# A change to a kernel

A Trainium2 kernel in Tile for eight cores. Each change is traced through the code before it is run; then its result is given, and at the end why.

## The inputs

From the reference program:

~~~python
kernel_name = 'mk_decoder_postln_d1_seqx_r8_80e7e4'
~~~

The reference program's inputs, by name, type and shape, before any split over the cores:

~~~text
x: bfloat16 [4, 256, 512]
ctx_4096: bfloat16 [4, 1601, 512]
L0_attn_w_qkv: bfloat16 [512, 6144]
L0_attn_w_o: bfloat16 [4096, 512]
L0_xattn_Wq: bfloat16 [1536, 512]
L0_xattn_Wk: bfloat16 [384, 512]
L0_xattn_Wv: bfloat16 [384, 512]
L0_xattn_Wo: bfloat16 [512, 1536]
L0_ffn_lora_A: bfloat16 [8, 16, 512]
L0_ffn_lora_B: bfloat16 [8, 512, 16]
L0_ffn_W: bfloat16 [512, 512]
L0_ffn_bias: bfloat16 [512]
L0_ffn_lora_weights: bfloat16 [8]
~~~

## The kernel

This version passes the check below.

~~~python
import numpy as np
import ml_dtypes
from concourse import mybir, bass
from concourse.libnrt import PhysicalAddress, logical_to_physical_core_id, get_dma_mask_from_physical
BF = mybir.dt.bfloat16
F32 = mybir.dt.float32
AF = mybir.ActivationFunctionType
OP = mybir.AluOpType
AX = mybir.AxisListType
POOL = mybir.EngineType.Pool
PAIR = ("core_a", "core_b")
GROUPS = [list(range(8))]
EPS = 1e-5
def input_shard_spec():
    return {
        "x": (PAIR, None, None),
        "ctx_4096": (PAIR, None, None),
        "L0_attn_w_o": ("hbm", None),
        "L0_xattn_Wq": ("hbm", None),
        "L0_xattn_Wk": ("hbm", None),
        "L0_xattn_Wv": ("hbm", None),
        "L0_xattn_Wo": (None, "hbm"),
    }
def _bf(a):
    return np.ascontiguousarray(a).astype(ml_dtypes.bfloat16)
def _tables():
    i = np.arange(128)
    eye = np.eye(128)
    mask = np.where(i[None, :] <= i[:, None], 0.0, -30000.0)
    tri = np.where(i[:, None] <= i[None, :], 1.0, 0.0)
    cst = np.concatenate([eye, -eye, tri, mask], axis=1)
    sel = np.zeros((2, 128, 2, 256))
    for hf in range(2):
        for t in range(2):
            c = 128 if t == hf else 0
            sel[hf, :, t, c:c + 128] = eye
    inv = 1.0 / 10000.0 ** (np.arange(0, 128, 2, dtype=np.float32) / 128)
    fr = np.arange(256, dtype=np.float32)[None, :] * np.concatenate([inv, inv])[:, None]
    trig = _bf(np.concatenate([np.cos(fr), np.where(i[:, None] < 64, 1.0, -1.0) * np.sin(fr)], axis=1))
    return _bf(cst), _bf(sel), trig
def kernel(tc, ins, outs):
    nc = tc.nc
    out = outs[0]
    cst_np, sel_np, trig_np = _tables()
    cst_d = nc.inline_tensor(cst_np, name="cst_tab")
    sel_d = nc.inline_tensor(sel_np, name="sel_tab")
    trig_d = nc.inline_tensor(trig_np, name="trig_tab")
    TE, V, S, G, SP = nc.tensor, nc.vector, nc.scalar, nc.gpsimd, nc.sync
    with (
        tc.sbuf_pool(name="cs", bufs=1) as cs,
        tc.sbuf_pool(name="wk", bufs=3) as wk,
        tc.psum_pool(name="pa", bufs=2) as pa,
        tc.psum_pool(name="pb", bufs=4) as pb,
    ):
        def bank(shape=(128, 512), dt=F32):
            return pb.tile(list(shape), dt, name="bank", tag="bank")
        def wide():
            return pa.tile([128, 2, 512], F32, name="wide", tag="wide")
        recv1 = cs.tile([128, 2, 512], BF, name="recv1")
        recv2 = cs.tile([128, 512], BF, name="recv2")
        fin = cs.tile([128, 8, 512], BF, name="fin")
        pid = SP.partition_id()
        hf = pid % 2
        xs = cs.tile([128, 2, 512], BF, name="xs")
        SP.dma_start(out=xs[:], in_=ins["x"][0].rearrange("(t p) d -> p t d", p=128))
        cst = cs.tile([128, 512], BF, name="cst")
        idt = cs.tile([128, 128], BF, name="idt")
        S.dma_start(out=idt[:], in_=cst_d[:, 0:128])
        ident = idt[:]
        negid, tri, mask = (cst[:, i * 128:(i + 1) * 128] for i in range(1, 4))
        trig = cs.tile([128, 512], BF, name="trig")
        warm = cs.tile([128, 512], BF, name="warm")
        V.memset(warm[:], 0.0)
        wp = bank()
        for i in range(6):
            TE.matmul(wp[:], lhsT=warm[:, 0:128], rhs=warm[:], start=True, stop=True)
        wqkv = ins["L0_attn_w_qkv"].rearrange("(k p) c -> p k c", p=128)
        wk_s = cs.tile([128, 4, 512], BF, name="wk_s")
        SP.dma_start(out=wk_s[:], in_=wqkv[:, :, bass.ds(hf * 512 + 4096, 512)])
        SP.dma_start(out=cst[:], in_=cst_d[:, :])
        SP.dma_start(out=trig[:], in_=trig_d[:, :])
        wq_s = [cs.tile([128, 4, 512], BF, name=f"wq_s{g}") for g in range(4)]
        wv_s = cs.tile([128, 4, 512], BF, name="wv_s")
        SP.dma_start(out=wq_s[0][:], in_=wqkv[:, :, bass.ds(hf * 2048, 512)])
        SP.dma_start(out=wv_s[:], in_=wqkv[:, :, bass.ds(hf * 512 + 5120, 512)])
        for g in range(1, 4):
            SP.dma_start(out=wq_s[g][:], in_=wqkv[:, :, bass.ds(hf * 2048 + g * 512, 512)])
        wo_s = cs.tile([128, 16, 512], BF, name="wo_s")
        wo_v = ins["L0_attn_w_o"].rearrange("(h p) c -> p h c", p=128)
        for g in range(2):
            SP.dma_start(out=wo_s[:, 8 * g:8 * g + 8, :], in_=wo_v[:, 8 * g:8 * g + 8, :])
        ctx = ins["ctx_4096"]
        wkT = cs.tile([128, 4, 192], BF, name="wkT")
        wvT = cs.tile([128, 4, 192], BF, name="wvT")
        wqT = cs.tile([128, 4, 768], BF, name="wqT")
        woT = cs.tile([128, 6, 512], BF, name="woT")
        SP.dma_start_transpose(out=wkT[:], in_=ins["L0_xattn_Wk"][:, :])
        SP.dma_start_transpose(out=wvT[:], in_=ins["L0_xattn_Wv"][:, :])
        ctxTl = cs.tile([128, 4, 16], BF, name="ctxTl")
        SP.dma_start_transpose(out=ctxTl[:], in_=ctx[0, 1585:1601])
        for c0, c1 in ((0, 512), (512, 1024), (1024, 1600)):
            t = cs.tile([128, 4, c1 - c0], BF, name=f"ctx_{c0}")
            SP.dma_start_transpose(out=t[:], in_=ctx[0, c0:c1])
            if c0 == 0:
                cparts = []
            cparts.append((c0, c1, t))
        SP.dma_start_transpose(out=wqT[:], in_=ins["L0_xattn_Wq"][:, :])
        SP.dma_start_transpose(out=woT[:], in_=ins["L0_xattn_Wo"][:, :])
        sel = cs.tile([128, 2, 256], BF, name="sel")
        SP.dma_start(out=sel[:], in_=sel_d[bass.ds(hf, 1)].rearrange("a p t c -> p (a t) c"))
        wf = cs.tile([128, 4, 512], BF, name="wf")
        SP.dma_start(out=wf[:], in_=ins["L0_ffn_W"].rearrange("(t p) d -> p t d", p=128))
        la = cs.tile([128, 512], BF, name="la")
        SP.dma_start(out=la[:], in_=ins["L0_ffn_lora_A"].rearrange("n r d -> (n r) d"))
        lb = cs.tile([128, 4, 8, 16], BF, name="lb")
        lbv = ins["L0_ffn_lora_B"].rearrange("n (t p) r -> t p n r", p=128)
        for t in range(4):
            SP.dma_start(out=lb[:, t], in_=lbv[t])
        bias = cs.tile([1, 512], BF, name="bias")
        SP.dma_start(out=bias[:], in_=ins["L0_ffn_bias"][None, :])
        lwt = cs.tile([1, 8], BF, name="lwt")
        SP.dma_start(out=lwt[:], in_=ins["L0_ffn_lora_weights"][None, :])
        ones = cs.tile([1, 128], BF, name="ones")
        V.memset(ones[:], 1.0)
        KT = cs.tile([97, 2, 1857], BF, name="KT")
        G.memset(KT[96:97], 1.0)
        VX = cs.tile([128, 15, 2, 97], BF, name="VX")
        G.memset(VX[:, :, :, 96:97], 1.0)
        xT = cs.tile([128, 4, 256], BF, name="xT")
        p = bank((128, 4, 256), BF)
        for k in range(4):
            for t in range(2):
                TE.transpose(p[:, k, t * 128:(t + 1) * 128], xs[:, t, k * 128:(k + 1) * 128], ident)
        V.tensor_copy(xT[:, 0:2, :], p[:, 0:2, :])
        S.copy(xT[:, 2:4, :], p[:, 2:4, :])
        cosb = trig[:, 0:256][:, None, :].to_broadcast([128, 2, 256])
        sinb = trig[:, 256:512][:, None, :].to_broadcast([128, 2, 256])
        trib = tri[:, None, None, :].to_broadcast([128, 2, 2, 128])
        kr = cs.tile([128, 4, 256], BF, name="kr")
        qr = cs.tile([128, 16, 256], BF, name="qr")
        vs = cs.tile([128, 2, 4, 129], BF, name="vs")
        G.memset(vs[:, :, :, 128:129], 1.0)
        yT = cs.tile([128, 16, 2, 128], BF, name="yT")
        rcs = cs.tile([128, 16, 2], F32, name="rcs")
        ascale = float(128 ** -0.5)
        live = {}
        def proj(w, c0, dst):
            p = bank((128, 2, 256))
            for i in range(2):
                for k in range(4):
                    TE.matmul(p[:, i, :], lhsT=w[:, k, c0 + i * 128:c0 + (i + 1) * 128], rhs=xT[:, k, :], start=(k == 0), stop=(k == 3))
            q = wk.tile([128, 2, 256], BF, name="q_sb")
            S.copy(q[:], p[:])
            t1 = wk.tile([128, 2, 256], BF, name="t1")
            G.tensor_mul(t1[:], q[:], cosb)
            t2 = wk.tile([128, 2, 256], BF, name="t2")
            V.tensor_mul(t2[0:64], q[64:128], sinb[64:128])
            V.tensor_mul(t2[64:128], q[0:64], sinb[0:64])
            V.tensor_add(dst, t1[:], t2[:])
        def vproj(t):
            p = bank()
            for k in range(4):
                TE.matmul(p[:], lhsT=xT[:, k, t * 128:(t + 1) * 128], rhs=wv_s[:, k, :], start=(k == 0), stop=(k == 3))
            S.copy(vs[:, t, :, 0:128], p[:].rearrange("p (a d) -> p a d", a=4))
        def scores(pr_):
            h0, j = 2 * pr_, pr_ // 2
            s = wide()
            qv = qr[:, h0:h0 + 2, :].rearrange("p h (t q) -> p t h q", t=2)
            TE.matmul(s[:, 0, :], lhsT=kr[:, j, 0:128], rhs=qv, start=True, stop=True)
            TE.matmul(s[:, 1, 0:256], lhsT=kr[:, j, 128:256], rhs=qr[:, h0:h0 + 2, 128:256], start=True, stop=True)
            sf = s[:].rearrange("p a b -> p (a b)")
            pt = wk.tile([128, 3, 2, 128], BF, name="pt")
            S.activation(pt[:].rearrange("p a h q -> p (a h q)"), sf[:, 0:768], AF.Exp, scale=ascale)
            V.tensor_mul(pt[:, 0:3:2], pt[:, 0:3:2], trib)
            live["s", pr_] = pt
        def values(pr_):
            h0, j = 2 * pr_, pr_ // 2
            pt = live.pop(("s", pr_))
            yn = wk.tile([128, 2, 2, 128], BF, name="yn")
            for i in range(2):
                y = bank((128, 2, 129))
                TE.matmul(y[:, 0, :], lhsT=pt[:, 0, i, :], rhs=vs[:, 0, j, :], start=True, stop=True)
                TE.matmul(y[:, 1, :], lhsT=pt[:, 1, i, :], rhs=vs[:, 0, j, :], start=True, stop=False)
                TE.matmul(y[:, 1, :], lhsT=pt[:, 2, i, :], rhs=vs[:, 1, j, :], start=False, stop=True)
                rc = rcs[:, h0 + i, :]
                V.reciprocal(rc, y[:, :, 128])
                V.tensor_mul(yn[:, i], y[:, :, 0:128], rc[:, :, None].to_broadcast([128, 2, 128]))
            live["y", pr_] = yn
        def flip(pr_):
            yn = live.pop(("y", pr_))
            p = bank((128, 2, 2, 128), BF)
            for i in range(2):
                for t in range(2):
                    TE.transpose(p[:, i, t, :], yn[:, i, t, :], ident)
            S.copy(yT[:, 2 * pr_:2 * pr_ + 2], p[:])
        def exact_self():
            for pr_ in range(8):
                h0, j = 2 * pr_, pr_ // 2
                s = wide()
                for i in range(2):
                    h = h0 + i
                    TE.matmul(s[:, i, 0:128], lhsT=qr[:, h, 0:128], rhs=kr[:, j, 0:128], start=True, stop=False)
                    TE.matmul(s[:, i, 0:128], lhsT=ident, rhs=mask, start=False, stop=True)
                    TE.matmul(s[:, i, 128:384], lhsT=qr[:, h, 128:256], rhs=kr[:, j, :], start=True, stop=False)
                    TE.matmul(s[:, i, 256:384], lhsT=ident, rhs=mask, start=False, stop=True)
                mx = wk.tile([128, 2, 2], F32, name="mx")
                V.reduce_max(mx[:, 0, :], s[:, :, 0:128], axis=AX.X)
                V.reduce_max(mx[:, 1, :], s[:, :, 128:384], axis=AX.X)
                nm = wk.tile([128, 2, 2], F32, name="nm")
                V.tensor_scalar(nm[:], mx[:], -ascale, None, op0=OP.mult)
                pr = wk.tile([128, 2, 384], BF, name="pr")
                sm = wk.tile([128, 2, 2], F32, name="sm")
                for i in range(2):
                    S.activation(pr[:, i, 0:128], s[:, i, 0:128], AF.Exp, bias=nm[:, 0, i:i + 1], scale=ascale, accum_out=sm[:, 0, i:i + 1])
                    S.activation(pr[:, i, 128:384], s[:, i, 128:384], AF.Exp, bias=nm[:, 1, i:i + 1], scale=ascale, accum_out=sm[:, 1, i:i + 1])
                rc = wk.tile([128, 2, 2], F32, name="rc")
                V.reciprocal(rc[:], sm[:])
                pts = wk.tile([128, 2, 384], BF, name="pts")
                for i in range(2):
                    V.tensor_scalar(pr[:, i, 0:128], pr[:, i, 0:128], rc[:, 0, i:i + 1], None, op0=OP.mult)
                    V.tensor_scalar(pr[:, i, 128:384], pr[:, i, 128:384], rc[:, 1, i:i + 1], None, op0=OP.mult)
                    q = bank((128, 3, 128), BF)
                    for c in range(3):
                        TE.transpose(q[:, c, :], pr[:, i, c * 128:(c + 1) * 128], ident)
                    V.tensor_copy(pts[:, i], q[:].rearrange("p c q -> p (c q)"))
                yp = bank((128, 2, 256))
                for i in range(2):
                    TE.matmul(yp[:, i, :], lhsT=vs[:, 0, j, 0:128], rhs=pts[:, i, 0:256], start=True, stop=False)
                    TE.matmul(yp[:, i, 128:256], lhsT=vs[:, 1, j, 0:128], rhs=pts[:, i, 256:384], start=False, stop=True)
                S.copy(yT[:, h0:h0 + 2], yp[:].rearrange("p h (t q) -> p h t q", t=2))
        ENG = [mybir.EngineType.PE, mybir.EngineType.Activation, mybir.EngineType.DVE, mybir.EngineType.Pool, mybir.EngineType.SP]
        def flag(vals, n, lo, hi):
            g = wk.tile([128, n], F32, name="fl_g")
            V.tensor_scalar(g[:], vals, lo, None, op0=OP.is_ge)
            V.scalar_tensor_tensor(g[:], vals, hi, g[:], op0=OP.is_le, op1=OP.mult)
            c = wk.tile([128, 1], F32, name="fl_c")
            V.reduce_sum(c[:], g[:], axis=AX.X)
            p = bank((128, 1))
            TE.matmul(p[0:1, :], lhsT=c[:], rhs=onec[:], start=True, stop=True)
            f = cs.tile([1, 1], mybir.dt.int32, name="fl_%d" % len(live.setdefault("flags", [])))
            live["flags"].append(f)
            V.tensor_scalar(f[:], p[0:1, :], -1.0, float(128 * n), op0=OP.mult, op1=OP.add)
            return f
        onec = cs.tile([128, 1], F32, name="onec")
        V.memset(onec[:], 1.0)
        def k_proj(src, n, c0, kv):
            p = bank()
            for k in range(4):
                TE.matmul(p[0:96, 0:n], lhsT=wkT[:, k, kv * 96:(kv + 1) * 96], rhs=src[:, k, :], start=(k == 0), stop=(k == 3))
            S.copy(KT[0:96, kv, c0:c0 + n], p[0:96, 0:n])
        def v_proj(src, n, st):
            p = bank()
            for k in range(4):
                TE.matmul(p[0:n, 0:192], lhsT=src[:, k, :], rhs=wvT[:, k, :], start=(k == 0), stop=(k == 3))
            V.tensor_copy(VX[0:n, st, :, 0:96], p[0:n, 0:192].rearrange("p (a d) -> p a d", a=2))
        fill = []
        for c0, c1, t in cparts:
            w = min(512, c1 - c0)
            for kv in range(2):
                fill.append(lambda t=t, w=w, c0=c0, kv=kv: k_proj(t[:, :, 0:w], w, c0, kv))
            for i in range(w // 128):
                fill.append(lambda t=t, i=i, c0=c0: v_proj(t[:, :, i * 128:(i + 1) * 128], 128, c0 // 128 + i))
        last = cs.tile([128, 4, 65], BF, name="ctx_last")
        V.tensor_copy(last[:, :, 0:64], cparts[2][2][:, :, 512:576])
        V.tensor_copy(last[:, :, 64:65], ctxTl[:, :, 15:16])
        for kv in range(2):
            fill.append(lambda kv=kv: k_proj(last[:], 65, 1536, kv))
        fill.append(lambda: v_proj(last[:], 65, 12))
        def filler(n):
            for _ in range(n):
                if fill:
                    fill.pop(0)()
        def qproj(p):
            proj(wq_s[p // 2], (p % 2) * 256, qr[:, 2 * p:2 * p + 2, :])
        proj(wk_s, 0, kr[:, 0:2, :])
        qproj(0)
        proj(wk_s, 256, kr[:, 2:4, :])
        qproj(1)
        vproj(0)
        vproj(1)
        for p in range(8):
            scores(p)
            if p + 2 < 8:
                qproj(p + 2)
            else:
                filler(2)
            if p >= 1:
                values(p - 1)
            if p >= 2:
                flip(p - 2)
        filler(2)
        values(7)
        flip(6)
        bad1 = flag(rcs[:].rearrange("p h t -> p (h t)"), 32, 1e-30, 1e20)
        filler(2)
        flip(7)
        filler(4)
        nbad = nc.values_load(bad1[0:1, 0:1], engines=ENG, min_val=0, max_val=4096)
        with tc.If(nbad > 0):
            exact_self()
        with tc.collective(replica_groups=GROUPS, shared_outs=[recv1[:], recv2[:], fin[:]], sems=4) as cc:
            def send(dst, src, sem, to_root=False):
                for arm in tc.SwitchCoreId([POOL], n=128):
                    me = arm.logical % 8
                    base = arm.logical - me
                    ps = arm.pa.phys
                    pd = logical_to_physical_core_id(base + (0 if to_root else me ^ 1), arm.node_id_4)
                    pp = PhysicalAddress.from_phys(pd)
                    cc.remote_dma(
                        dst(me), src, remote_sem=cc.sems[sem], pid=pp.pnc, routing_id=pp.rid,
                        dma_engine_mask=get_dma_mask_from_physical(ps, pd),
                    )
            z1 = []
            for t in range(2):
                p = bank()
                for h in range(16):
                    TE.matmul(p[:], lhsT=yT[:, h, t, :], rhs=wo_s[:, h, :], start=(h == 0), stop=(h == 15))
                snd1 = cs.tile([128, 512], BF, name=f"snd1_{t}")
                V.tensor_copy(snd1[:], p[:])
                z1.append(p)
                send(lambda me: recv1[:, t, :], snd1[:], t)
                cc.wait_inc(cc.sems[t], 16, acquire=[recv1[:, t, :]])
            filler(100)
            lwp = bank((128, 8))
            TE.matmul(lwp[:], lhsT=ones[:], rhs=lwt[:], start=True, stop=True)
            lws = cs.tile([128, 8], F32, name="lws")
            V.tensor_scalar(lws[:], lwp[:], 2.0, None, op0=OP.mult)
            lbs = cs.tile([128, 4, 8, 16], BF, name="lbs")
            for t in range(4):
                V.tensor_mul(lbs[:, t], lb[:, t], lws[:, :, None].to_broadcast([128, 8, 16]))
            lbT = cs.tile([128, 512], BF, name="lbT")
            p = bank((128, 512), BF)
            for t in range(4):
                TE.transpose(p[:, t * 128:(t + 1) * 128], lbs[:, t].rearrange("p n r -> p (n r)"), ident)
            V.tensor_copy(lbT[:], p[:])
            weT = cs.tile([128, 4, 512], BF, name="weT")
            for k in range(4):
                p = bank()
                TE.matmul(p[:], lhsT=la[:, k * 128:(k + 1) * 128], rhs=lbT[:], start=True, stop=False)
                for t in range(4):
                    TE.matmul(p[:, t * 128:(t + 1) * 128], lhsT=wf[:, t, k * 128:(k + 1) * 128], rhs=ident, start=False, stop=(t == 3))
                S.copy(weT[:, k, :], p[:])
            def layernorm(dst, z):
                st = wk.tile([128, 6], F32, name="lnst")
                V.bn_stats(st[:], z)
                ag = wk.tile([128, 2], F32, name="lnag")
                V.bn_aggr(ag[:], st[:])
                rs = wk.tile([128, 1], F32, name="lnrs")
                V.tensor_scalar(rs[:], ag[:, 1:2], EPS, None, op0=OP.add)
                G.tensor_tensor(rs[:], rs[:], mhalf[:], op=OP.pow)
                V.tensor_scalar(dst, z, ag[:, 0:1], rs[:], op0=OP.subtract, op1=OP.mult)
            mhalf = cs.tile([128, 1], F32, name="mhalf")
            V.memset(mhalf[:], -0.5)
            x1 = cs.tile([128, 2, 512], BF, name="x1")
            for t in range(2):
                TE.matmul(z1[t][:], lhsT=ident, rhs=xs[:, t, :], start=False, stop=False, skip_group_check=True)
                TE.matmul(z1[t][:], lhsT=ident, rhs=recv1[:, t, :], start=False, stop=True, skip_group_check=True)
                layernorm(x1[:, t, :], z1[t][:])
            x1T = cs.tile([128, 4, 256], BF, name="x1T")
            for kk in range(2):
                p = bank((128, 2, 256))
                for k in range(2):
                    for t in range(2):
                        TE.matmul(p[:, k, :], lhsT=x1[:, t, (2 * kk + k) * 128:(2 * kk + k + 1) * 128], rhs=sel[:, t, :], start=(t == 0), stop=(t == 1))
                S.copy(x1T[:, 2 * kk:2 * kk + 2, :], p[:])
            QT = cs.tile([97, 2, 8, 128], BF, name="QT")
            for h in range(0, 8, 2):
                p = bank((128, 2, 256))
                for i in range(2):
                    for k in range(4):
                        TE.matmul(p[0:96, i, :], lhsT=wqT[:, k, (h + i) * 96:(h + i + 1) * 96], rhs=x1T[:, k, :], start=(k == 0), stop=(k == 3))
                S.copy(QT[0:96, :, h:h + 2, :], p[0:96].rearrange("p h (t q) -> p t h q", t=2))
            for kv in range(2):
                k_proj(x1T, 256, 1601, kv)
            for t in range(2):
                v_proj(x1T[:, :, t * 128:(t + 1) * 128], 128, 13 + t)
            xscale = float(96 ** -0.5)
            tiles = [(st * 128, 128) for st in range(12)] + [(1536, 65), (1601, 128), (1729, 128)]
            def max_pass(qt, kv):
                mx2 = wk.tile([128, 4, 2], F32, name="mx2")
                for h in range(4):
                    for c, (c0, n) in enumerate(((0, 1024), (1024, 833))):
                        s = wide()
                        sf = s[:].rearrange("p a b -> p (a b)")
                        for o in range(0, n, 512):
                            w = min(512, n - o)
                            TE.matmul(sf[:, o:o + w], lhsT=QT[0:96, qt, 4 * kv + h, :], rhs=KT[0:96, kv, c0 + o:c0 + o + w], start=True, stop=True)
                        V.reduce_max(mx2[:, h, c:c + 1], sf[:, 0:n], axis=AX.X)
                m = wk.tile([128, 4], BF, name="mxb")
                V.reduce_max(m[:], mx2[:], axis=AX.X)
                p = bank()
                for h in range(4):
                    TE.matmul(p[96:97, h * 128:(h + 1) * 128], lhsT=m[:, h:h + 1], rhs=negid, start=True, stop=True, tile_position=(0, 96))
                V.tensor_copy(QT[96:97, qt, 4 * kv:4 * kv + 4, :], p[96:97, :].rearrange("p (h q) -> p h q", h=4))
            OT = cs.tile([128, 2, 6, 128], BF, name="OT")
            def main_pass(qt, kv):
                acc = bank((128, 4, 97))
                for st, (c0, n) in enumerate(tiles):
                    p = bank()
                    TE.matmul(p[0:n, :], lhsT=KT[:, kv, c0:c0 + n], rhs=QT[:, qt, 4 * kv:4 * kv + 4, :], start=True, stop=True)
                    e = wk.tile([128, 4, 128], BF, name="pexp")
                    S.activation(e[0:n], p[0:n, :].rearrange("p (h q) -> p h q", h=4), AF.Exp, scale=xscale)
                    for h in range(4):
                        TE.matmul(acc[:, h, :], lhsT=e[0:n, h, :], rhs=VX[0:n, st, kv, :], start=(st == 0 and h == 0), stop=(st == 14), skip_group_check=True)
                rc = wk.tile([128, 4], F32, name="xrc")
                V.reciprocal(rc[:], acc[:, :, 96])
                o = wk.tile([128, 4, 96], BF, name="xo")
                V.tensor_mul(o[:], acc[:, :, 0:96], rc[:, :, None].to_broadcast([128, 4, 96]))
                of = o[:].rearrange("p h d -> p (h d)")
                p = bank((128, 3, 128), BF)
                for c in range(3):
                    TE.transpose(p[:, c, :], of[:, c * 128:(c + 1) * 128], ident)
                V.tensor_copy(OT[:, qt, 3 * kv:3 * kv + 3, :], p[:])
            snd2 = cs.tile([128, 512], BF, name="snd2")
            max_pass(0, 0)
            max_pass(0, 1)
            main_pass(0, 0)
            max_pass(1, 0)
            main_pass(0, 1)
            p = bank()
            for c in range(6):
                TE.matmul(p[:], lhsT=OT[:, 0, c, :], rhs=woT[:, c, :], start=(c == 0), stop=(c == 5))
            V.tensor_copy(snd2[:], p[:])
            send(lambda me: recv2[:], snd2[:], 2)
            cc.wait_inc(cc.sems[2], 16, acquire=[recv2[:]])
            max_pass(1, 1)
            main_pass(1, 0)
            main_pass(1, 1)
            z2 = bank()
            for t in range(2):
                TE.matmul(z2[:], lhsT=sel[:, t, 128:256], rhs=x1[:, t, :], start=(t == 0), stop=False)
            TE.matmul(z2[:], lhsT=ident, rhs=recv2[:], start=False, stop=False)
            for c in range(6):
                TE.matmul(z2[:], lhsT=OT[:, 1, c, :], rhs=woT[:, c, :], start=False, stop=(c == 5))
            x2 = cs.tile([128, 512], BF, name="x2")
            layernorm(x2[:], z2[:])
            x2T = cs.tile([128, 4, 128], BF, name="x2T")
            p = bank((128, 4, 128), BF)
            for k in range(4):
                TE.transpose(p[:, k, :], x2[:, k * 128:(k + 1) * 128], ident)
            V.tensor_copy(x2T[:], p[:])
            z3 = bank()
            TE.matmul(z3[:], lhsT=ones[:], rhs=bias[:], start=True, stop=False)
            TE.matmul(z3[:], lhsT=ident, rhs=x2[:], start=False, stop=False)
            for k in range(4):
                TE.matmul(z3[:], lhsT=x2T[:, k, :], rhs=weT[:, k, :], start=False, stop=(k == 3))
            x3 = cs.tile([128, 512], BF, name="x3")
            layernorm(x3[:], z3[:])
            send(lambda me: fin[:, me, :], x3[:], 3, to_root=True)
            for arm in tc.SwitchCoreId([POOL], n=128):
                if arm.logical % 8 == 0:
                    ps0 = arm.pa.phys
                    tot = sum(
                        bin(get_dma_mask_from_physical(logical_to_physical_core_id(arm.logical + r, arm.node_id_4), ps0)).count("1")
                        for r in range(8)
                    )
                    cc.wait_inc(cc.sems[3], tot, acquire=[fin[:]])
        root = SP.partition_id()
        with tc.If(root == 0):
            SP.dma_start(out=out.rearrange("b (t p) d -> p b t d", p=128), in_=fin[:].rearrange("p (b t) d -> p b t d", t=2))
~~~

## The check

Each version is built for the chip and then run in the instruction-level simulator with its race detector on. The run must end, and the outputs must be finite and agree with the reference within bounds. A version can fail by a data race, a semaphore race, a deadlock, NaN or inf, wrong values, a read of memory that it has not written, or a refusal by the build. The simulator fills memory that was never written with NaN and refuses most reads of bytes that still belong to an earlier tile. Tile gives a tile its slot at its first write; tiles of one tag take their slots in the order in which the code first writes them, while other ready work may be reordered; a deadlock over slots is found when the kernel is built.

## Change 1, to the kernel above

~~~diff
--- before.py
+++ after.py
@@ -11,6 +11,7 @@
 PAIR = ("core_a", "core_b")
 GROUPS = [list(range(8))]
 EPS = 1e-5
+SHIFT = 20.0
 def input_shard_spec():
     return {
         "x": (PAIR, None, None),
@@ -50,10 +51,13 @@
         tc.sbuf_pool(name="cs", bufs=1) as cs,
         tc.sbuf_pool(name="wk", bufs=3) as wk,
         tc.psum_pool(name="pa", bufs=2) as pa,
-        tc.psum_pool(name="pb", bufs=4) as pb,
+        tc.psum_pool(name="pb", bufs=2) as pb,
+        tc.psum_pool(name="pc", bufs=2) as pc,
     ):
         def bank(shape=(128, 512), dt=F32):
             return pb.tile(list(shape), dt, name="bank", tag="bank")
+        def aux(shape=(128, 512), dt=F32):
+            return pc.tile(list(shape), dt, name="aux", tag="aux")
         def wide():
             return pa.tile([128, 2, 512], F32, name="wide", tag="wide")
         recv1 = cs.tile([128, 2, 512], BF, name="recv1")
@@ -122,12 +126,13 @@
         SP.dma_start(out=lwt[:], in_=ins["L0_ffn_lora_weights"][None, :])
         ones = cs.tile([1, 128], BF, name="ones")
         V.memset(ones[:], 1.0)
-        KT = cs.tile([97, 2, 1857], BF, name="KT")
+        KT = cs.tile([97, 2, 1920], BF, name="KT")
+        G.memset(KT[0:96, :, 1601:1664], 0.0)
         G.memset(KT[96:97], 1.0)
         VX = cs.tile([128, 15, 2, 97], BF, name="VX")
         G.memset(VX[:, :, :, 96:97], 1.0)
         xT = cs.tile([128, 4, 256], BF, name="xT")
-        p = bank((128, 4, 256), BF)
+        p = aux((128, 4, 256), BF)
         for k in range(4):
             for t in range(2):
                 TE.transpose(p[:, k, t * 128:(t + 1) * 128], xs[:, t, k * 128:(k + 1) * 128], ident)
@@ -145,7 +150,7 @@
         ascale = float(128 ** -0.5)
         live = {}
         def proj(w, c0, dst):
-            p = bank((128, 2, 256))
+            p = aux((128, 2, 256))
             for i in range(2):
                 for k in range(4):
                     TE.matmul(p[:, i, :], lhsT=w[:, k, c0 + i * 128:c0 + (i + 1) * 128], rhs=xT[:, k, :], start=(k == 0), stop=(k == 3))
@@ -158,7 +163,7 @@
             V.tensor_mul(t2[64:128], q[0:64], sinb[0:64])
             V.tensor_add(dst, t1[:], t2[:])
         def vproj(t):
-            p = bank()
+            p = aux()
             for k in range(4):
                 TE.matmul(p[:], lhsT=xT[:, k, t * 128:(t + 1) * 128], rhs=wv_s[:, k, :], start=(k == 0), stop=(k == 3))
             S.copy(vs[:, t, :, 0:128], p[:].rearrange("p (a d) -> p a d", a=4))
@@ -171,7 +176,7 @@
             sf = s[:].rearrange("p a b -> p (a b)")
             pt = wk.tile([128, 3, 2, 128], BF, name="pt")
             S.activation(pt[:].rearrange("p a h q -> p (a h q)"), sf[:, 0:768], AF.Exp, scale=ascale)
-            V.tensor_mul(pt[:, 0:3:2], pt[:, 0:3:2], trib)
+            (V if pr_ % 2 else G).tensor_mul(pt[:, 0:3:2], pt[:, 0:3:2], trib)
             live["s", pr_] = pt
         def values(pr_):
             h0, j = 2 * pr_, pr_ // 2
@@ -188,7 +193,7 @@
             live["y", pr_] = yn
         def flip(pr_):
             yn = live.pop(("y", pr_))
-            p = bank((128, 2, 2, 128), BF)
+            p = aux((128, 2, 2, 128), BF)
             for i in range(2):
                 for t in range(2):
                     TE.transpose(p[:, i, t, :], yn[:, i, t, :], ident)
@@ -219,11 +224,11 @@
                 for i in range(2):
                     V.tensor_scalar(pr[:, i, 0:128], pr[:, i, 0:128], rc[:, 0, i:i + 1], None, op0=OP.mult)
                     V.tensor_scalar(pr[:, i, 128:384], pr[:, i, 128:384], rc[:, 1, i:i + 1], None, op0=OP.mult)
-                    q = bank((128, 3, 128), BF)
+                    q = aux((128, 3, 128), BF)
                     for c in range(3):
                         TE.transpose(q[:, c, :], pr[:, i, c * 128:(c + 1) * 128], ident)
                     V.tensor_copy(pts[:, i], q[:].rearrange("p c q -> p (c q)"))
-                yp = bank((128, 2, 256))
+                yp = aux((128, 2, 256))
                 for i in range(2):
                     TE.matmul(yp[:, i, :], lhsT=vs[:, 0, j, 0:128], rhs=pts[:, i, 0:256], start=True, stop=False)
                     TE.matmul(yp[:, i, 128:256], lhsT=vs[:, 1, j, 0:128], rhs=pts[:, i, 256:384], start=False, stop=True)
@@ -235,7 +240,7 @@
             V.scalar_tensor_tensor(g[:], vals, hi, g[:], op0=OP.is_le, op1=OP.mult)
             c = wk.tile([128, 1], F32, name="fl_c")
             V.reduce_sum(c[:], g[:], axis=AX.X)
-            p = bank((128, 1))
+            p = aux((128, 1))
             TE.matmul(p[0:1, :], lhsT=c[:], rhs=onec[:], start=True, stop=True)
             f = cs.tile([1, 1], mybir.dt.int32, name="fl_%d" % len(live.setdefault("flags", [])))
             live["flags"].append(f)
@@ -244,12 +249,12 @@
         onec = cs.tile([128, 1], F32, name="onec")
         V.memset(onec[:], 1.0)
         def k_proj(src, n, c0, kv):
-            p = bank()
+            p = aux()
             for k in range(4):
                 TE.matmul(p[0:96, 0:n], lhsT=wkT[:, k, kv * 96:(kv + 1) * 96], rhs=src[:, k, :], start=(k == 0), stop=(k == 3))
             S.copy(KT[0:96, kv, c0:c0 + n], p[0:96, 0:n])
         def v_proj(src, n, st):
-            p = bank()
+            p = aux()
             for k in range(4):
                 TE.matmul(p[0:n, 0:192], lhsT=src[:, k, :], rhs=wvT[:, k, :], start=(k == 0), stop=(k == 3))
             V.tensor_copy(VX[0:n, st, :, 0:96], p[0:n, 0:192].rearrange("p (a d) -> p a d", a=2))
@@ -310,6 +315,19 @@
                         dst(me), src, remote_sem=cc.sems[sem], pid=pp.pnc, routing_id=pp.rid,
                         dma_engine_mask=get_dma_mask_from_physical(ps, pd),
                     )
+            mhalf = cs.tile([128, 1], F32, name="mhalf")
+            V.memset(mhalf[:], -0.5)
+            def layernorm(dst, z):
+                st = wk.tile([128, 6], F32, name="lnst")
+                V.bn_stats(st[:], z)
+                ag = wk.tile([128, 2], F32, name="lnag")
+                V.bn_aggr(ag[:], st[:])
+                rs = wk.tile([128, 1], F32, name="lnrs")
+                V.tensor_scalar(rs[:], ag[:, 1:2], EPS, None, op0=OP.add)
+                G.tensor_tensor(rs[:], rs[:], mhalf[:], op=OP.pow)
+                V.tensor_scalar(dst, z, ag[:, 0:1], rs[:], op0=OP.subtract, op1=OP.mult)
+            QT = cs.tile([97, 2, 8, 128], BF, name="QT")
+            G.memset(QT[96:97], -SHIFT * 96 ** 0.5)
             z1 = []
             for t in range(2):
                 p = bank()
@@ -319,133 +337,185 @@
                 V.tensor_copy(snd1[:], p[:])
                 z1.append(p)
                 send(lambda me: recv1[:, t, :], snd1[:], t)
-                cc.wait_inc(cc.sems[t], 16, acquire=[recv1[:, t, :]])
-            filler(100)
-            lwp = bank((128, 8))
-            TE.matmul(lwp[:], lhsT=ones[:], rhs=lwt[:], start=True, stop=True)
-            lws = cs.tile([128, 8], F32, name="lws")
-            V.tensor_scalar(lws[:], lwp[:], 2.0, None, op0=OP.mult)
-            lbs = cs.tile([128, 4, 8, 16], BF, name="lbs")
-            for t in range(4):
-                V.tensor_mul(lbs[:, t], lb[:, t], lws[:, :, None].to_broadcast([128, 8, 16]))
-            lbT = cs.tile([128, 512], BF, name="lbT")
-            p = bank((128, 512), BF)
-            for t in range(4):
-                TE.transpose(p[:, t * 128:(t + 1) * 128], lbs[:, t].rearrange("p n r -> p (n r)"), ident)
-            V.tensor_copy(lbT[:], p[:])
-            weT = cs.tile([128, 4, 512], BF, name="weT")
-            for k in range(4):
-                p = bank()
-                TE.matmul(p[:], lhsT=la[:, k * 128:(k + 1) * 128], rhs=lbT[:], start=True, stop=False)
-                for t in range(4):
-                    TE.matmul(p[:, t * 128:(t + 1) * 128], lhsT=wf[:, t, k * 128:(k + 1) * 128], rhs=ident, start=False, stop=(t == 3))
-                S.copy(weT[:, k, :], p[:])
-            def layernorm(dst, z):
-                st = wk.tile([128, 6], F32, name="lnst")
-                V.bn_stats(st[:], z)
-                ag = wk.tile([128, 2], F32, name="lnag")
-                V.bn_aggr(ag[:], st[:])
-                rs = wk.tile([128, 1], F32, name="lnrs")
-                V.tensor_scalar(rs[:], ag[:, 1:2], EPS, None, op0=OP.add)
-                G.tensor_tensor(rs[:], rs[:], mhalf[:], op=OP.pow)
-                V.tensor_scalar(dst, z, ag[:, 0:1], rs[:], op0=OP.subtract, op1=OP.mult)
-            mhalf = cs.tile([128, 1], F32, name="mhalf")
-            V.memset(mhalf[:], -0.5)
+                TE.matmul(p[:], lhsT=ident, rhs=xs[:, t, :], start=False, stop=False, skip_group_check=True)
             x1 = cs.tile([128, 2, 512], BF, name="x1")
             for t in range(2):
-                TE.matmul(z1[t][:], lhsT=ident, rhs=xs[:, t, :], start=False, stop=False, skip_group_check=True)
+                cc.wait_inc(cc.sems[t], 16, acquire=[recv1[:, t, :]])
                 TE.matmul(z1[t][:], lhsT=ident, rhs=recv1[:, t, :], start=False, stop=True, skip_group_check=True)
                 layernorm(x1[:, t, :], z1[t][:])
             x1T = cs.tile([128, 4, 256], BF, name="x1T")
             for kk in range(2):
-                p = bank((128, 2, 256))
+                p = aux((128, 2, 256))
                 for k in range(2):
                     for t in range(2):
                         TE.matmul(p[:, k, :], lhsT=x1[:, t, (2 * kk + k) * 128:(2 * kk + k + 1) * 128], rhs=sel[:, t, :], start=(t == 0), stop=(t == 1))
-                S.copy(x1T[:, 2 * kk:2 * kk + 2, :], p[:])
-            QT = cs.tile([97, 2, 8, 128], BF, name="QT")
-            for h in range(0, 8, 2):
-                p = bank((128, 2, 256))
+                if kk:
+                    S.copy(x1T[:, 2 * kk:2 * kk + 2, :], p[:])
+                else:
+                    V.tensor_copy(x1T[:, 2 * kk:2 * kk + 2, :], p[:])
+            def q_proj(h):
+                p = aux((128, 2, 256))
                 for i in range(2):
                     for k in range(4):
                         TE.matmul(p[0:96, i, :], lhsT=wqT[:, k, (h + i) * 96:(h + i + 1) * 96], rhs=x1T[:, k, :], start=(k == 0), stop=(k == 3))
-                S.copy(QT[0:96, :, h:h + 2, :], p[0:96].rearrange("p h (t q) -> p t h q", t=2))
-            for kv in range(2):
-                k_proj(x1T, 256, 1601, kv)
+                V.tensor_copy(QT[0:96, :, h:h + 2, :], p[0:96].rearrange("p h (t q) -> p t h q", t=2))
+            q_proj(0)
+            q_proj(2)
+            filler(100)
+            k_proj(x1T, 256, 1664, 0)
             for t in range(2):
                 v_proj(x1T[:, :, t * 128:(t + 1) * 128], 128, 13 + t)
             xscale = float(96 ** -0.5)
-            tiles = [(st * 128, 128) for st in range(12)] + [(1536, 65), (1601, 128), (1729, 128)]
-            def max_pass(qt, kv):
-                mx2 = wk.tile([128, 4, 2], F32, name="mx2")
+            rows = [128] * 12 + [65, 128, 128]
+            groups = [(2 * g, 2 * g + 1) for g in range(7)] + [(14,)]
+            OT = cs.tile([128, 2, 6, 128], BF, name="OT")
+            xr = cs.tile([128, 2, 8], F32, name="xr")
+            def exact_block(qt, kv):
+                mx2 = wk.tile([128, 4, 4], F32, name="fx_mx", bufs=1)
                 for h in range(4):
-                    for c, (c0, n) in enumerate(((0, 1024), (1024, 833))):
-                        s = wide()
-                        sf = s[:].rearrange("p a b -> p (a b)")
-                        for o in range(0, n, 512):
-                            w = min(512, n - o)
-                            TE.matmul(sf[:, o:o + w], lhsT=QT[0:96, qt, 4 * kv + h, :], rhs=KT[0:96, kv, c0 + o:c0 + o + w], start=True, stop=True)
-                        V.reduce_max(mx2[:, h, c:c + 1], sf[:, 0:n], axis=AX.X)
-                m = wk.tile([128, 4], BF, name="mxb")
+                    for c, (k0, w) in enumerate(((0, 512), (512, 512), (1024, 512))):
+                        p = aux()
+                        TE.matmul(p[:, 0:w], lhsT=QT[0:96, qt, 4 * kv + h, :], rhs=KT[0:96, kv, k0:k0 + w], start=True, stop=True)
+                        V.reduce_max(mx2[:, h, c:c + 1], p[:, 0:w], axis=AX.X)
+                    p = aux()
+                    for k0, w, o in ((1536, 65, 0), (1664, 256, 65)):
+                        TE.matmul(p[:, o:o + w], lhsT=QT[0:96, qt, 4 * kv + h, :], rhs=KT[0:96, kv, k0:k0 + w], start=True, stop=True)
+                    V.reduce_max(mx2[:, h, 3:4], p[:, 0:321], axis=AX.X)
+                m = wk.tile([128, 4], BF, name="fx_m", bufs=1)
                 V.reduce_max(m[:], mx2[:], axis=AX.X)
-                p = bank()
+                p = aux()
                 for h in range(4):
                     TE.matmul(p[96:97, h * 128:(h + 1) * 128], lhsT=m[:, h:h + 1], rhs=negid, start=True, stop=True, tile_position=(0, 96))
                 V.tensor_copy(QT[96:97, qt, 4 * kv:4 * kv + 4, :], p[96:97, :].rearrange("p (h q) -> p h q", h=4))
-            OT = cs.tile([128, 2, 6, 128], BF, name="OT")
-            def main_pass(qt, kv):
-                acc = bank((128, 4, 97))
-                for st, (c0, n) in enumerate(tiles):
-                    p = bank()
-                    TE.matmul(p[0:n, :], lhsT=KT[:, kv, c0:c0 + n], rhs=QT[:, qt, 4 * kv:4 * kv + 4, :], start=True, stop=True)
-                    e = wk.tile([128, 4, 128], BF, name="pexp")
+                acc = aux((128, 4, 97))
+                for st in range(15):
+                    n = rows[st]
+                    p = aux()
+                    TE.matmul(p[:], lhsT=KT[:, kv, st * 128:(st + 1) * 128], rhs=QT[:, qt, 4 * kv:4 * kv + 4, :], start=True, stop=True)
+                    e = wk.tile([128, 4, 128], BF, name="fx_e", bufs=2)
                     S.activation(e[0:n], p[0:n, :].rearrange("p (h q) -> p h q", h=4), AF.Exp, scale=xscale)
                     for h in range(4):
                         TE.matmul(acc[:, h, :], lhsT=e[0:n, h, :], rhs=VX[0:n, st, kv, :], start=(st == 0 and h == 0), stop=(st == 14), skip_group_check=True)
-                rc = wk.tile([128, 4], F32, name="xrc")
+                rc = wk.tile([128, 4], F32, name="fx_r", bufs=1)
                 V.reciprocal(rc[:], acc[:, :, 96])
-                o = wk.tile([128, 4, 96], BF, name="xo")
+                o = wk.tile([128, 4, 96], BF, name="fx_o", bufs=1)
                 V.tensor_mul(o[:], acc[:, :, 0:96], rc[:, :, None].to_broadcast([128, 4, 96]))
                 of = o[:].rearrange("p h d -> p (h d)")
-                p = bank((128, 3, 128), BF)
+                p = aux((128, 3, 128), BF)
                 for c in range(3):
                     TE.transpose(p[:, c, :], of[:, c * 128:(c + 1) * 128], ident)
                 V.tensor_copy(OT[:, qt, 3 * kv:3 * kv + 3, :], p[:])
+            class Block:
+                def __init__(self, qt, kv):
+                    self.qt, self.kv, self.acc, self.e = qt, kv, None, {}
+                def st(self, g):
+                    p = wide()
+                    for i, st in enumerate(groups[g]):
+                        TE.matmul(p[:, i, :], lhsT=KT[:, self.kv, st * 128:(st + 1) * 128], rhs=QT[:, self.qt, 4 * self.kv:4 * self.kv + 4, :], start=True, stop=True)
+                    n = len(groups[g])
+                    e = wk.tile([128, 2, 4, 128], BF, name="pexp", bufs=4)
+                    S.activation(e[:, 0:n].rearrange("p a h q -> p (a h q)"), p[:, 0:n].rearrange("p a b -> p (a b)"), AF.Exp, scale=xscale)
+                    self.e[g] = e
+                def av(self, g):
+                    if self.acc is None:
+                        self.acc = bank((128, 4, 97))
+                    e = self.e.pop(g)
+                    for i, st in enumerate(groups[g]):
+                        n = rows[st]
+                        for h in range(4):
+                            TE.matmul(self.acc[:, h, :], lhsT=e[0:n, i, h, :], rhs=VX[0:n, st, self.kv, :], start=(st == 0 and h == 0), stop=(st == 14), skip_group_check=True)
+                def end(self):
+                    rc = xr[:, self.qt, 4 * self.kv:4 * self.kv + 4]
+                    V.reciprocal(rc, self.acc[:, :, 96])
+                    o = wk.tile([128, 4, 96], BF, name="xo")
+                    V.tensor_mul(o[:], self.acc[:, :, 0:96], rc[:, :, None].to_broadcast([128, 4, 96]))
+                    of = o[:].rearrange("p h d -> p (h d)")
+                    p = aux((128, 3, 128), BF)
+                    for c in range(3):
+                        TE.transpose(p[:, c, :], of[:, c * 128:(c + 1) * 128], ident)
+                    V.tensor_copy(OT[:, self.qt, 3 * self.kv:3 * self.kv + 3, :], p[:])
+            def run(steps, after={}):
+                for i in range(len(steps) + 2):
+                    if i < len(steps):
+                        steps[i][0].st(steps[i][1])
+                    if i >= 2:
+                        b, g = steps[i - 2]
+                        b.av(g)
+                        if g == len(groups) - 1:
+                            b.end()
+                        if (b.qt, b.kv, g) in after:
+                            after[b.qt, b.kv, g]()
+            def exact_half(qt):
+                for kv in range(2):
+                    exact_block(qt, kv)
+            def finish_own():
+                z2 = bank()
+                for t in range(2):
+                    TE.matmul(z2[:], lhsT=sel[:, t, 128:256], rhs=x1[:, t, :], start=(t == 0), stop=False)
+                TE.matmul(z2[:], lhsT=ident, rhs=recv2[:], start=False, stop=False)
+                for c in range(6):
+                    TE.matmul(z2[:], lhsT=OT[:, 1, c, :], rhs=woT[:, c, :], start=False, stop=(c == 5))
+                x2 = wk.tile([128, 512], BF, name="x2", bufs=1)
+                layernorm(x2[:], z2[:])
+                x2T = wk.tile([128, 4, 128], BF, name="x2T", bufs=1)
+                p = aux((128, 4, 128), BF)
+                for k in range(4):
+                    TE.transpose(p[:, k, :], x2[:, k * 128:(k + 1) * 128], ident)
+                V.tensor_copy(x2T[:], p[:])
+                z3 = bank()
+                TE.matmul(z3[:], lhsT=ones[:], rhs=bias[:], start=True, stop=False)
+                TE.matmul(z3[:], lhsT=ident, rhs=x2[:], start=False, stop=False)
+                for k in range(4):
+                    TE.matmul(z3[:], lhsT=x2T[:, k, :], rhs=weT[:, k, :], start=False, stop=(k == 3))
+                layernorm(x3[:], z3[:])
+            x3 = cs.tile([128, 512], BF, name="x3")
             snd2 = cs.tile([128, 512], BF, name="snd2")
-            max_pass(0, 0)
-            max_pass(0, 1)
-            main_pass(0, 0)
-            max_pass(1, 0)
-            main_pass(0, 1)
-            p = bank()
-            for c in range(6):
-                TE.matmul(p[:], lhsT=OT[:, 0, c, :], rhs=woT[:, c, :], start=(c == 0), stop=(c == 5))
-            V.tensor_copy(snd2[:], p[:])
-            send(lambda me: recv2[:], snd2[:], 2)
-            cc.wait_inc(cc.sems[2], 16, acquire=[recv2[:]])
-            max_pass(1, 1)
-            main_pass(1, 0)
-            main_pass(1, 1)
-            z2 = bank()
-            for t in range(2):
-                TE.matmul(z2[:], lhsT=sel[:, t, 128:256], rhs=x1[:, t, :], start=(t == 0), stop=False)
-            TE.matmul(z2[:], lhsT=ident, rhs=recv2[:], start=False, stop=False)
-            for c in range(6):
-                TE.matmul(z2[:], lhsT=OT[:, 1, c, :], rhs=woT[:, c, :], start=False, stop=(c == 5))
-            x2 = cs.tile([128, 512], BF, name="x2")
-            layernorm(x2[:], z2[:])
-            x2T = cs.tile([128, 4, 128], BF, name="x2T")
-            p = bank((128, 4, 128), BF)
-            for k in range(4):
-                TE.transpose(p[:, k, :], x2[:, k * 128:(k + 1) * 128], ident)
-            V.tensor_copy(x2T[:], p[:])
-            z3 = bank()
-            TE.matmul(z3[:], lhsT=ones[:], rhs=bias[:], start=True, stop=False)
-            TE.matmul(z3[:], lhsT=ident, rhs=x2[:], start=False, stop=False)
-            for k in range(4):
-                TE.matmul(z3[:], lhsT=x2T[:, k, :], rhs=weT[:, k, :], start=False, stop=(k == 3))
-            x3 = cs.tile([128, 512], BF, name="x3")
-            layernorm(x3[:], z3[:])
+            def second_kv():
+                q_proj(4)
+                q_proj(6)
+                k_proj(x1T, 256, 1664, 1)
+            def ffn_weights():
+                lwp = bank((128, 8))
+                TE.matmul(lwp[:], lhsT=ones[:], rhs=lwt[:], start=True, stop=True)
+                lws = cs.tile([128, 8], F32, name="lws")
+                V.tensor_scalar(lws[:], lwp[:], 2.0, None, op0=OP.mult)
+                lbs = cs.tile([128, 4, 8, 16], BF, name="lbs")
+                for t in range(4):
+                    V.tensor_mul(lbs[:, t], lb[:, t], lws[:, :, None].to_broadcast([128, 8, 16]))
+                lbT = cs.tile([128, 512], BF, name="lbT")
+                p = aux((128, 512), BF)
+                for t in range(4):
+                    TE.transpose(p[:, t * 128:(t + 1) * 128], lbs[:, t].rearrange("p n r -> p (n r)"), ident)
+                V.tensor_copy(lbT[:], p[:])
+                for k in range(4):
+                    p = aux()
+                    TE.matmul(p[:], lhsT=la[:, k * 128:(k + 1) * 128], rhs=lbT[:], start=True, stop=False)
+                    for t in range(4):
+                        TE.matmul(p[:, t * 128:(t + 1) * 128], lhsT=wf[:, t, k * 128:(k + 1) * 128], rhs=ident, start=False, stop=(t == 3))
+                    S.copy(weT[:, k, :], p[:])
+            def give_partner():
+                nb = nc.values_load(state["a"][0:1, 0:1], engines=ENG, min_val=0, max_val=1024)
+                with tc.If(nb > 0):
+                    exact_half(0)
+                p = aux()
+                for c in range(6):
+                    TE.matmul(p[:], lhsT=OT[:, 0, c, :], rhs=woT[:, c, :], start=(c == 0), stop=(c == 5))
+                V.tensor_copy(snd2[:], p[:])
+                send(lambda me: recv2[:], snd2[:], 2)
+                cc.wait_inc(cc.sems[2], 16, acquire=[recv2[:]])
+            def check_a():
+                state["a"] = flag(xr[:, 0, :], 8, 1e-30, 1e20)
+            weT = cs.tile([128, 4, 512], BF, name="weT")
+            state = {}
+            blocks = [Block(qt, kv) for qt in range(2) for kv in range(2)]
+            run([(b, g) for b in blocks for g in range(len(groups))],
+                {(0, 0, 1): second_kv, (0, 1, 1): ffn_weights, (0, 1, 7): check_a, (1, 0, 3): give_partner})
+            bad = flag(xr[:, 1, :], 8, 1e-30, 1e20)
+            finish_own()
+            nb = nc.values_load(bad[0:1, 0:1], engines=ENG, min_val=0, max_val=1024)
+            with tc.If(nb > 0):
+                exact_half(1)
+                finish_own()
             send(lambda me: fin[:, me, :], x3[:], 3, to_root=True)
             for arm in tc.SwitchCoreId([POOL], n=128):
                 if arm.logical % 8 == 0:
~~~

### Trace

1. The diff, in order.
 - `SHIFT = 20.0` is added.
 - PSUM: `pb` goes from 4 to 2 slots, and a new `pc` has 2 slots under tag `aux`.
 - `KT` widens from 1857 to 1920 columns, with a zero memset over 1601:1664.
 - `xT`, `proj`, `vproj`, `flip`, `exact_self`, `flag`, `k_proj` and `v_proj` take `aux` tiles.
 - The causal multiply alternates between `G` and `V`.
 - `mhalf`, `layernorm` and `QT` move up, and row 96 of `QT` becomes a constant.
 - The two `recv1` waits move after both sends.
 - `filler(100)` moves after `q_proj(0)` and `q_proj(2)`.
 - `max_pass` and `main_pass` become `Block` with `run`, `pexp` (4 slots) and `xr`; `exact_block` stands behind two `tc.If`.
 - `finish_own` may run twice.

2. PSUM space. `wide` is 2 slots of two banks, 4 in all; `bank` has 2 and `aux` has 2. The sum is 8, and the Trainium skill's PSUM page gives 8 banks of 2 KiB. `aux((128, 4, 256), BF)` is 2048 bytes, exactly one bank. `acc` is 4*97*4 = 1552 bytes. Each fits.

3. Do the two `bank` slots deadlock? `values` uses one `y` at a time. Then `z1[0]` and `z1[1]` take both slots. Until their layernorms no code writes another `bank` tile, since `filler`, `x1T` and `q_proj` use `aux`. Next comes acc(0,0) in slot A and acc(0,1) in slot B. `lwp` is written after (0,1,1), when acc(0,0) has been read by `end`, so it takes A and is freed by `lws`. acc(1,0) then takes A, acc(1,1) takes B, and `z2` and `z3` follow. No tile needs a third slot.

4. Do the two `aux` slots deadlock? Most users write, evacuate once and finish. `exact_self` writes q, q, yp, each q being copied to `pts` before yp needs a slot. `exact_block` holds `acc` in one slot over 15 trips, while each `p` uses the other and is freed by its exp. The final transpose tile can use the slot of the last `p`. No cycle forms.

5. Is `z1` still right? After h=15, `V.tensor_copy(snd1[:], p[:])` reads, then `TE.matmul(p[:], lhsT=ident, rhs=xs...start=False` adds. The read precedes the write in code and both name one tile, so the write waits for it. No start on that bank follows before the `recv1` matmul, and the other z1 is in another bank. The sum remains partial + x + partner.

6. Can the moved waits hang? Each core now sends t=0 and t=1, then waits for 16 on `sems[0]` and 16 on `sems[1]`. Neither send depends on a receive. Each semaphore still has one partner transfer, so no increment is mixed. `recv1[:, t, :]` is read only after its own wait. For `sems[2]`, the send depends on `OT[:, 0]` and its own `If`, not on `recv2`. The second `If` comes after that wait, on both cores.

7. Key layout. Context fills columns 0:1600, and `last` fills 1536:1601. The memset fills 1601:1664 in rows 0:96, while row 96 is 1.0 everywhere. x1 keys go to 1664:1920. Tile st=0 reads 0:128, st=12 reads 1536:1664, and st=14 reads 1792:1920. Every byte has a writer. In st=12 the 63 padding rows give exp(-20), but `rows[12]` is 65 and `e[0:n, i, h, :]` with `VX[0:n, ...]` leaves them out. The denominator column is therefore right.

8. Is the filler complete? There are 3 parts of 6 items and 3 for `last`, 21 in all. Used beforehand are 2+2 in the loop, then 2, 2, 4, making 12. The remaining 9 run in `filler(100)` before block (0,0). The kv=1 context keys are among them.

9. Does block (0,1) read unwritten `QT`? Steps number 32. `second_kv` runs at i=3, when `av` of (0,0,1) is done. It writes heads 4..7 and `KT[.., 1, 1664:1920]`. Block (0,1) first scores at i=8. `q_proj` writes both query halves, so qt=1 is covered as well. Row 96 comes from `G.memset(QT[96:97], -SHIFT * 96 ** 0.5)`, about -196, which after `xscale` is -20.

10. Softmax walk. g=0 writes `p[:, 0]` and `p[:, 1]` of a `wide`, and exp reads 1024 fp32. At g=7 only `(14,)` is present, and both exp and `av` touch only index 0. Live `pexp` tiles are at most 3 of 4. `acc` starts only at st=0, h=0; heads 1..3 find cleared bits and overwrite, as the PSUM page describes for disjoint columns. No other start enters that bank while it is open.

11. Can the fixed shift break values? With scores near zero the sum is about 1857*e^-20, near 4e-6, and its reciprocal about 3e5 lies inside 1e-30..1e20. Bf16 keeps relative precision at that size. Larger scores are safe to about 108 before exp overflows, and the flag then selects `exact_block`.

12. Flags. `check_a` follows `b.end()` for (0,1,7), so all 8 entries of `xr[:, 0, :]` exist. A good result yields -1024+1024 = 0, and the bound 1024 matches 128*8. `bad` follows the last `end`. `exact_half(0)` rewrites row 96 for qt=0 only, while block (1,0) is half done with qt=1 and its `acc` in `bank`.

13. `finish_own` needs `weT`, written by `ffn_weights` after (0,1,1), and `x3`, allocated before the call. Its second call rewrites `x2`, `x2T` (1 slot each, earlier readers done) and `x3` before the send. `state` and `weT` are bound before `run` executes.

14. Engine legality. `G.tensor_mul` on `pt` has SBUF operands only, and `G.memset` touches SBUF only. `V.tensor_mul(o[:], acc, rc)` has one PSUM input. Every new score output is at most 512 fp32 columns. In `exact_block` columns 0:65 and 65:321 share a bank, and the second start clears bits, not data.

15. SBUF growth. `pexp` rises from 3072 to 8192 bytes and the fallback tiles add about 3 KiB. A rough total near 195,000 bytes stands against about 208 KiB, so the margin exceeds 5 KiB.

16. Forecast. The riskiest new access is the full-width read of `KT` at st=12, closed by `G.memset(KT[0:96, :, 1601:1664], 0.0)` and `rows[12]` = 65. What remains open is the builder's treatment of `tc.If` inside the collective, which no printed line contradicts. A pass is expected.

Verdict before the run: it passes the check (chance of passing: 80 in 100).

### Result

The version passed the check.

## Why change 1 passed

A near version deadlocked:

~~~text
concourse.bass_interp.DeadlockException: Deadlock detected!
Tile bank_1874 (needed by I-1834, BassTileConditionalBlock from kernel.py::479) is waiting for a slot of tag 'bank' (without tag= or offset=, a tile's tag is its name) of pool 'pb' (bufs=4); only 1 of that tag's slots is held (by bank_1772), but this control-flow block can't start until as many are free as its body uses.
If the tiles on a line above must be live at the same time, raise bufs= for their tag or give some of them another tag.
Core 0, ins I-2142, InstMatmult from kernel.py::483 deadlocked waiting for instruction I-2032, InstTensorCopy from kernel.py::414 to complete in instruction I-2142
[cut]
~~~

From that version to this one (the hunks that bear on the fault; 13 others are left out):

~~~diff
--- before.py
+++ after.py
@@ -52,8 +52,11 @@
         tc.sbuf_pool(name="wk", bufs=3) as wk,
         tc.psum_pool(name="pa", bufs=2) as pa,
-        tc.psum_pool(name="pb", bufs=4) as pb,
+        tc.psum_pool(name="pb", bufs=2) as pb,
+        tc.psum_pool(name="pc", bufs=2) as pc,
     ):
         def bank(shape=(128, 512), dt=F32):
             return pb.tile(list(shape), dt, name="bank", tag="bank")
+        def aux(shape=(128, 512), dt=F32):
+            return pc.tile(list(shape), dt, name="aux", tag="aux")
         def wide():
             return pa.tile([128, 2, 512], F32, name="wide", tag="wide")
@@ -368,20 +371,39 @@
             OT = cs.tile([128, 2, 6, 128], BF, name="OT")
             xr = cs.tile([128, 2, 8], F32, name="xr")
-            def max_pass(qt, kv):
-                mx2 = wk.tile([128, 4, 2], F32, name="mx2")
+            def exact_block(qt, kv):
+                mx2 = wk.tile([128, 4, 4], F32, name="fx_mx", bufs=1)
                 for h in range(4):
-                    for c, (c0, n) in enumerate(((0, 1024), (1024, 833))):
-                        s = wide()
-                        sf = s[:].rearrange("p a b -> p (a b)")
-                        parts = [(0, 512, 0), (512, 512, 512)] if c == 0 else [(1024, 512, 0), (1536, 65, 512), (1664, 256, 577)]
-                        for k0, w, o in parts:
-                            TE.matmul(sf[:, o:o + w], lhsT=QT[0:96, qt, 4 * kv + h, :], rhs=KT[0:96, kv, k0:k0 + w], start=True, stop=True)
-                        V.reduce_max(mx2[:, h, c:c + 1], sf[:, 0:n], axis=AX.X)
-                m = wk.tile([128, 4], BF, name="mxb")
+                    for c, (k0, w) in enumerate(((0, 512), (512, 512), (1024, 512))):
+                        p = aux()
+                        TE.matmul(p[:, 0:w], lhsT=QT[0:96, qt, 4 * kv + h, :], rhs=KT[0:96, kv, k0:k0 + w], start=True, stop=True)
+                        V.reduce_max(mx2[:, h, c:c + 1], p[:, 0:w], axis=AX.X)
+                    p = aux()
+                    for k0, w, o in ((1536, 65, 0), (1664, 256, 65)):
+                        TE.matmul(p[:, o:o + w], lhsT=QT[0:96, qt, 4 * kv + h, :], rhs=KT[0:96, kv, k0:k0 + w], start=True, stop=True)
+                    V.reduce_max(mx2[:, h, 3:4], p[:, 0:321], axis=AX.X)
+                m = wk.tile([128, 4], BF, name="fx_m", bufs=1)
                 V.reduce_max(m[:], mx2[:], axis=AX.X)
-                p = bank()
+                p = aux()
                 for h in range(4):
                     TE.matmul(p[96:97, h * 128:(h + 1) * 128], lhsT=m[:, h:h + 1], rhs=negid, start=True, stop=True, tile_position=(0, 96))
                 V.tensor_copy(QT[96:97, qt, 4 * kv:4 * kv + 4, :], p[96:97, :].rearrange("p (h q) -> p h q", h=4))
+                acc = aux((128, 4, 97))
+                for st in range(15):
+                    n = rows[st]
+                    p = aux()
+                    TE.matmul(p[:], lhsT=KT[:, kv, st * 128:(st + 1) * 128], rhs=QT[:, qt, 4 * kv:4 * kv + 4, :], start=True, stop=True)
+                    e = wk.tile([128, 4, 128], BF, name="fx_e", bufs=2)
+                    S.activation(e[0:n], p[0:n, :].rearrange("p (h q) -> p h q", h=4), AF.Exp, scale=xscale)
+                    for h in range(4):
+                        TE.matmul(acc[:, h, :], lhsT=e[0:n, h, :], rhs=VX[0:n, st, kv, :], start=(st == 0 and h == 0), stop=(st == 14), skip_group_check=True)
+                rc = wk.tile([128, 4], F32, name="fx_r", bufs=1)
+                V.reciprocal(rc[:], acc[:, :, 96])
+                o = wk.tile([128, 4, 96], BF, name="fx_o", bufs=1)
+                V.tensor_mul(o[:], acc[:, :, 0:96], rc[:, :, None].to_broadcast([128, 4, 96]))
+                of = o[:].rearrange("p h d -> p (h d)")
+                p = aux((128, 3, 128), BF)
+                for c in range(3):
+                    TE.transpose(p[:, c, :], of[:, c * 128:(c + 1) * 128], ident)
+                V.tensor_copy(OT[:, qt, 3 * kv:3 * kv + 3, :], p[:])
             class Block:
                 def __init__(self, qt, kv):
@@ -426,8 +448,5 @@
             def exact_half(qt):
                 for kv in range(2):
-                    max_pass(qt, kv)
-                for kv in range(2):
-                    b = Block(qt, kv)
-                    run([(b, g) for g in range(len(groups))])
+                    exact_block(qt, kv)
             def finish_own():
                 z2 = bank()
~~~

The place most likely to break is `with tc.If(nb > 0): exact_half(0)` inside `give_partner`. It runs after `av` of (1, 0, 3), while `self.acc` of block (1,0) is open: its matmuls continue to group 7, after the block.

The near version's message states the rule that decides the case: a control-flow block cannot start until as many slots of a tag are free as its body uses. There the body took `bank` tiles in `max_pass` and for the inner `Block`'s `self.acc`, from the same 4 slots. One was held by bank_1772, likely the outer accumulator, although the message does not name it. The accumulator could not be released before later matmuls, and those were placed behind the block.

The new version separates the lifetimes. `self.acc = bank((128, 4, 97))` stays in `pb`, while `exact_block` takes only `aux()` tiles from `pc`, plus its own `fx_` tags. No `aux` tile is live across the `If`: each is evacuated by instructions written before it. The body also takes no `wide` tile.

PSUM still adds up: 4 + 2 + 2 = 8 banks. The original kernel's only fallback block, `exact_self`, stood where every earlier `bank` tile had its last reader before the block.

On a chip. No chip run of this version is shown, and a pass in the simulator leaves that open.

The trace in hindsight. Steps 3 and 4 decided it by slot counts, but neither used the rule that, as the message puts it, a block can't start until as many of the tag's slots are free as its body uses. Step 12 came closest, noting that `exact_half(0)` runs with the qt=1 "`acc` in `bank`", without saying why that matters. Step 16 names the `KT` read as riskiest; the near version shows it was the block's start.

Step 11 is false in "the flag then selects `exact_block`" at about 108: the lower bound 1e-30 trips once the sum passes 1e30, a top score near 89. Step 6 is false in "then waits for 16": `wait_inc` only declares the count, and the `recv1` readers wait. Step 7 is false in "Context fills columns 0:1600": the third part has `w` = 512, so the three parts write 0:1536, and `last` writes the rest; every column still has a writer. Step 8 is false in its last sentence for columns 0:1024, whose kv=1 keys are projected before `filler(100)`; only those of 1024:1601 are left to it.

The result settles the open doubt about `tc.If` inside the collective for build and simulator. The taken fallback is not shown by the result.

To carry over. When a `tc.If` is placed while an accumulator stays open across it, count for each tag the slots that the body uses plus those held over the block, and check that they fit in `bufs`.
